# A change to a kernel

A Trainium2 kernel in raw Bass. Each change is traced through the code before it is run; then its result is given, and at the end why.

## The inputs

From the reference program:

~~~python
kernel_name = 'mk_adj_resnorm_d2_adj_r2_101dca'
_drawn_inputs = setup_inputs
def setup_inputs(seed: int=0):
    np.random.seed(seed)
    _w = jnp.asarray
    def _rec_inputs():
        import jax
        import jax.numpy as jnp
        _gk = jax.random.key(seed)
        x = -0.0003929 + 0.9999 * jax.random.normal(jax.random.fold_in(_gk, 1), (8, 1024, 256), jnp.float32)
        _a = jax.random.bernoulli(jax.random.fold_in(_gk, 2), 0.015625, (8, 1024, 1024))
        _a = jnp.logical_or(_a, jnp.swapaxes(_a, -1, -2))
        _a = jnp.logical_or(_a, jnp.eye(1024, dtype=bool))
        _af = _a.astype(jnp.float32)
        _af = _af * jax.random.uniform(jax.random.fold_in(_gk, 3), (8, 1024, 1024), jnp.float32, 0.05, 1)
        adj = _af
        return (x, adj)
    x, adj = _rec_inputs()
    def _L0_gnn_setup():
        import jax, jax.numpy as jnp
        import numpy as np
        EPS = 1e-06
        key = jax.random.key(seed)
        k1, k2, k3 = jax.random.split(key, 3)
        B, N, F, O = (8, 2048, 256, 256)
        x = jax.random.normal(k1, (B, N, F), dtype=jnp.float32)
        adj = jax.random.uniform(k2, (B, N, N), dtype=jnp.float32)
        W = jax.random.normal(k3, (O, 2 * F), dtype=jnp.float32) * (1.0 / np.sqrt(2 * F))
        return {'x': x, 'adj': adj, 'W': W}
    _L0_gnn_all = _L0_gnn_setup()
    _L0_gnn_in = {k: v for k, v in _L0_gnn_all.items() if k in ('W',)}
    del _L0_gnn_all
    def _L1_gnn_setup():
        import jax, jax.numpy as jnp
        import numpy as np
        N = 4096
        F = 256
        C = 256
        key = jax.random.key(seed)
        k1, k2, k3 = jax.random.split(key, 3)
        X = jax.random.normal(k1, (1, N, F), dtype=jnp.float32)
        A = jax.random.uniform(k2, (1, N, N), dtype=jnp.float32)
        kernel = jax.random.normal(k3, (F, C), dtype=jnp.float32) * (1.0 / np.sqrt(F))
        bias = jnp.zeros((C,), dtype=jnp.float32)
        return {'X': X, 'A': A, 'kernel': kernel, 'bias': bias}
    _L1_gnn_all = _L1_gnn_setup()
    _L1_gnn_in = {k: v for k, v in _L1_gnn_all.items() if k in ('kernel', 'bias')}
    del _L1_gnn_all
    return {'x': x, 'adj': adj, 'L0_gnn_W': _L0_gnn_in['W'], 'L1_gnn_kernel': _L1_gnn_in['kernel'], 'L1_gnn_bias': _L1_gnn_in['bias']}
def setup_inputs(seed=0):
    import zlib
    import numpy as np
    out = dict(_drawn_inputs(seed))
    spreads = {'L1_gnn_bias': (0.0, 0.1)}
    factors = {}
    for name, (base, spread) in spreads.items():
        noise = np.random.default_rng([zlib.crc32(name.encode()), seed]).standard_normal(out[name].shape)
        drawn = base * np.exp(spread * noise) if base else spread * noise
        out[name] = jnp.asarray(drawn.astype(out[name].dtype))
    for name, factor in factors.items():
        out[name] = (out[name] * factor).astype(out[name].dtype)
    return out
~~~

## The kernel

This version passes the check below.

~~~python
import concourse.bass as bass
from concourse import mybir
from contextlib import ExitStack
F32 = mybir.dt.float32
F32R = mybir.dt.float32r
ALU = mybir.AluOpType
ACT = mybir.ActivationFunctionType
P = 128
B, N, F = 8, 1024, 256
T = N // P
FT = F // P
H = 2
NH = N // H
TH = T // H
CH = 4
JC = T // CH
NB = 4
NR = 4
XP = 2
WARM = 14
LINE = 128
HALF = LINE // 8
PART = (slice(0, NH // 2), slice(NH // 2, NH))
DEG_EPS = 1e-6
LN_EPS = 1e-5
def gnn_two_layers(nc, adjT, adjN, x, xT, w, k, bias, out):
    ctx = ExitStack()
    with ctx:
        def sb(name, shape, dt=F32, align=32):
            return ctx.enter_context(nc.sbuf_tensor(name, shape, dt, align_bytes=align))
        def sem(name):
            return ctx.enter_context(nc.semaphore(name))
        raw = sb("adj_raw", [P, H, T, NH], F32, LINE)
        a_hi = sb("adj_hi", [P, H * T * NH], F32R, LINE)
        a_lo = sb("adj_lo", [P, H * T * NH], F32R, LINE)
        x_hi = sb("x_hi", [P, T, F], F32R, LINE)
        x_lo = sb("x_lo", [P, T, F], F32R, LINE)
        xt_hi = sb("xt_hi", [P, T, FT, P], F32R, LINE)
        xt_lo = sb("xt_lo", [P, T, FT, P], F32R, LINE)
        gath_hi = sb("gath_hi", [P, FT, N], F32R, LINE)
        gath_lo = sb("gath_lo", [P, FT, N], F32R, LINE)
        x1s_hi = sb("x1s_hi", [P, T, F], F32R, LINE)
        x1s_lo = sb("x1s_lo", [P, T, F], F32R, LINE)
        x_sb = sb("x_sb", [P, T, F])
        xt_raw = sb("xt_raw", [P, T, FT, P])
        x1 = sb("x1", [P, T, F])
        nat = sb("adj_nat", [P, NR, N])
        diag = sb("adj_diag", [P, T, P])
        pad = sb("pad", [P, HALF], F32, LINE)
        w_hi = sb("w_hi", [P, FT, 2 * F], F32R)
        w_lo = sb("w_lo", [P, FT, 2 * F], F32R)
        k_hi = sb("k_hi", [P, FT, F], F32R)
        k_lo = sb("k_lo", [P, FT, F], F32R)
        bias_sb = sb("bias_sb", [P, F])
        u1 = sb("u1", [P, 2, F])
        ident = sb("ident", [P, 1, P])
        deg = sb("deg", [P, T])
        deg_c = sb("deg_c", [P, TH])
        rdeg = sb("rdeg", [P, TH])
        stats = sb("stats", [P, TH, 6])
        smean = sb("smean", [P, TH])
        dmean = sb("dmean", [P, TH])
        dmean2 = sb("dmean2", [P, TH])
        cv = sb("cv", [P, TH])
        v = sb("rs_value", [P, 2 * TH])
        s = sb("rs_root", [P, 2 * TH])
        r = sb("rs_recip", [P, 2 * TH])
        c = sb("rs_corr", [P, 2 * TH])
        d = sb("rs_sum", [P, 2 * TH])
        dh = sb("dh", [P, H, 2 * TH])
        rstd1 = sb("rstd1", [P, TH])
        nb = sb("nb", [P, TH])
        w_raw = x1[:, 0:2 * FT, :].rearrange("p (f o) c -> p f (o c)", f=FT)
        k_raw = u1
        ring_a = ctx.enter_context(nc.psum_tensor("ring_a", [P, NB, 512], F32))
        ring_b = ctx.enter_context(nc.psum_tensor("ring_b", [P, NB, 512], F32))
        w_loaded, k_loaded, bias_loaded = sem("w_loaded"), sem("k_loaded"), sem("bias_loaded")
        xt0_loaded = [sem(f"xt0_loaded{i}") for i in range(XP)]
        xt_loaded = sem("xt_loaded")
        x_first_loaded = [sem(f"x_first_loaded{h}") for h in range(H)]
        raw_first_loaded = [sem(f"raw_first_loaded{i}") for i in range(CH)]
        x_loaded = [sem(f"x_loaded{h}") for h in range(H)]
        raw_loaded = [[sem(f"raw_loaded{h}{i}") for i in range(CH)] for h in range(H)]
        nat_loaded = [sem(f"nat_loaded{i}") for i in range(NR)]
        x1_free = [sem(f"x1_free{h}") for h in range(H)]
        warm_ready = sem("warm_ready")
        ident_zero, ident_done = sem("ident_zero"), sem("ident_done")
        w_hi_done, w_lo_done = sem("w_hi_done"), sem("w_lo_done")
        k_hi_done, k_lo_done = sem("k_hi_done"), sem("k_lo_done")
        x_first_hi, x_first_lo = sem("x_first_hi"), sem("x_first_lo")
        adj_first_hi, adj_first_lo = sem("adj_first_hi"), sem("adj_first_lo")
        x_hi_done, x_lo_done = sem("x_hi_done"), sem("x_lo_done")
        xt_hi_done, xt_lo_done = sem("xt_hi_done"), sem("xt_lo_done")
        adj_hi_done, adj_lo_done = sem("adj_hi_done"), sem("adj_lo_done")
        diag_ready = sem("diag_ready")
        diag_hi_done, diag_lo_done = sem("diag_hi_done"), sem("diag_lo_done")
        deg_done, deg_read = sem("deg_done"), sem("deg_read")
        deg_clamped, rdeg_done = sem("deg_clamped"), sem("rdeg_done")
        agg_done, agg_hi_done, agg_lo_done = sem("agg_done"), sem("agg_hi_done"), sem("agg_lo_done")
        proj0_done, proj0_scaled, proj0_read = sem("proj0_done"), sem("proj0_scaled"), sem("proj0_read")
        resid0_done = sem("resid0_done")
        stats_done = sem("stats_done")
        dmean_done, dmean2_done = sem("dmean_done"), sem("dmean2_done")
        var_ready = sem("var_ready")
        root_done = sem("root_done")
        recip_done, corr_done, sum_done = sem("recip_done"), sem("corr_done"), sem("sum_done")
        rstd_done, nb_done = sem("rstd_done"), sem("nb_done")
        x1_done = sem("x1_done")
        x1s_hi_done, x1s_lo_done = sem("x1s_hi_done"), sem("x1s_lo_done")
        g_done, g_hi_done, g_lo_done = sem("g_done"), sem("g_hi_done"), sem("g_lo_done")
        proj1_done, proj1_read = sem("proj1_done"), sem("proj1_read")
        resid1_done = sem("resid1_done")
        out_done = sem("out_done")
        last_out_done = sem("last_out_done")
        block = ctx.enter_context(nc.Block())
        def xt_pieces(t, first, end):
            return t[:, first * T // XP:end * T // XP, :, :].rearrange("p t f c -> p (t f c)")
        def xt_source(n, first, end):
            return xT[n, first:end].rearrange("q p m -> p q m")
        def xt_target(first, end):
            return xt_pieces(xt_raw, first, end).rearrange("p (q m) -> p q m", q=end - first)
        def x_half(t, h):
            return t[:, h * TH:(h + 1) * TH, :]
        def adj_block(t, h, j, i0, n):
            at = (h * T + j) * NH + i0
            return t[:, at:at + n]
        def adj_chunk(t, h, i):
            at = (h * T + i * JC) * NH
            return t[:, at:at + JC * NH]
        def raw_chunk(h, i):
            return raw[:, h, i * JC:(i + 1) * JC, :].rearrange("p j m -> p (j m)")
        def adj_diagonal(t, h):
            step = NH + P
            at = h * T * NH + h * TH * NH
            back = 0 if h == 0 else TH * step - TH * NH
            flat = t[:, at - back:at - back + TH * step]
            return flat.rearrange("p (q m) -> p q m", m=step)[:, :, back:back + P]
        def x_pair(t, i):
            return t[:, i * JC:(i + 1) * JC, :]
        def gath(t, n):
            h, f = n // FT, n % FT
            return t[:, f, h * NH:(h + 1) * NH]
        def last_g1(f, i):
            return ring_b[:, FT + f, 0:NH // 2] if i == 0 else ring_a[:, 2 + f, 0:NH // 2]
        def proj1_bank(t):
            return ring_a[:, t % NB, 0:F]
        def last_proj1_bank(t):
            return ring_a[:, t % NB, 0:F] if t % NB < 2 else ring_b[:, t % NB - 2, 0:F]
        @block.sync
        def _(sp):
            def load_adj(n, h, chunks=range(CH)):
                for i in chunks:
                    sp.dma_start(raw[:, h, i * JC:(i + 1) * JC, :],
                                 adjT[n, h, :, i * JC:(i + 1) * JC, :]).then_inc(raw_loaded[h][i], 16)
            def load_x(n, h):
                sp.dma_start(x_half(x_sb, h), x_half(x[n], h)).then_inc(x_loaded[h], 16)
            def load_rows(n, t):
                i = t % NR
                sp.dma_start(nat[:, i, :], adjN[n, :, t, :]).then_inc(nat_loaded[i], 16)
            def store(b, h):
                sp.wait_ge(out_done, b * H + h + 1)
                sp.dma_start(x_half(out[b], h), x_half(x1, h)).then_inc(x1_free[h], 16)
            for i in range(CH):
                loaded = x_first_loaded[i // 2] if i % 2 == 0 else x_loaded[i // 2]
                sp.dma_start(x_pair(x_sb, i), x_pair(x[0], i)).then_inc(loaded, 16)
                sp.dma_start(raw[:, 0, JC * i, :], adjT[0, 0, :, JC * i, :]).then_inc(raw_first_loaded[i], 16)
                sp.dma_start(raw[:, 0, JC * i + 1, :],
                             adjT[0, 0, :, JC * i + 1, :]).then_inc(raw_loaded[0][i], 16)
            sp.dma_start(w_raw, w).then_inc(w_loaded, 16)
            sp.dma_start(xt_target(0, 1), xt_source(0, 0, 1)).then_inc(xt0_loaded[0], 16)
            load_rows(0, 0)
            load_adj(0, 1)
            for t in range(1, NR):
                load_rows(0, t)
            sp.dma_start(xt_target(1, XP), xt_source(0, 1, XP)).then_inc(xt0_loaded[1], 16)
            sp.dma_start(k_raw[:], k).then_inc(k_loaded, 16)
            sp.dma_start(bias_sb[:], bias).then_inc(bias_loaded, 16)
            for t in range(NR, T):
                sp.wait_ge(deg_done, t - NR + 1)
                load_rows(0, t)
            def batch(b, more, first=False):
                for h in range(H):
                    sp.wait_ge(diag_ready, b * H + h + 1)
                    load_adj(b + 1, h)
                if first:
                    sp.wait_ge(xt_lo_done, XP)
                    sp.dma_start(xt_target(0, XP), xt_source(1, 0, XP)).then_inc(xt_loaded, 16)
                else:
                    store(b - 1, 1)
                for h in range(H):
                    sp.wait_ge(resid0_done, b * (T // 2) + TH // 2 * (h + 1))
                    load_x(b + 1, h)
                for t in range(NR):
                    sp.wait_ge(deg_done, b * T + NR + t + 1)
                    load_rows(b + 1, t)
                if more:
                    sp.wait_ge(xt_lo_done, b * XP + 2 * XP)
                    sp.dma_start(xt_target(0, XP), xt_source(b + 2, 0, XP)).then_inc(xt_loaded, 16)
                store(b, 0)
                for t in range(NR, T):
                    sp.wait_ge(deg_done, b * T + T + t - NR + 1)
                    load_rows(b + 1, t)
            batch(0, True, True)
            with sp.Fori(1, B - 2) as b:
                batch(b, True)
            batch(B - 2, False)
            store(B - 2, 1)
            store(B - 1, 0)
            for first, ready, n in ((T - 2, last_out_done, 1), (TH, out_done, B * H)):
                sp.wait_ge(ready, n)
                sp.dma_start(out[B - 1, :, first:first + 2, :],
                             x1[:, first:first + 2, :]).then_inc(x1_free[1], 16)
            for h in range(H):
                sp.wait_ge(x1_free[h], 16 * (B + 1 + h))
        @block.gpsimd
        def _(pool):
            nc.gpsimd.memset(ident[:], 0.0).then_inc(ident_zero, 1)
            pool.wait_ge(ident_zero, 1)
            nc.gpsimd.affine_select(out=ident[:, 0, :], in_=ident[:, 0, :], compare_op=ALU.not_equal,
                                    fill=1.0, base=0, pattern=[[-1, P]],
                                    channel_multiplier=1).then_inc(ident_done, 1)
        @block.scalar
        def _(act):
            def copy(o, i):
                return nc.scalar.activation(o, i, ACT.Copy)
            def split_adj(n, h, i):
                act.wait_ge(raw_loaded[h][i], 16 * (n + 1))
                copy(adj_chunk(a_hi, h, i), raw_chunk(h, i)).then_inc(adj_hi_done, 1)
            def split_x(n, h):
                act.wait_ge(x_loaded[h], 16 * (n + 1))
                copy(x_half(x_hi, h), x_half(x_sb, h)).then_inc(x_hi_done, 1)
            def split_xt(i):
                copy(xt_pieces(xt_hi, i, i + 1), xt_pieces(xt_raw, i, i + 1)).then_inc(xt_hi_done, 1)
            def degree(n, t):
                act.wait_ge(nat_loaded[t % NR], 16 * (n * (T // NR) + t // NR + 1))
                nc.scalar.activation(nat[:, t % NR, :], nat[:, t % NR, :], ACT.Copy,
                                     accum_out=deg[:, t:t + 1]).then_inc(deg_done, 1)
            def read_agg(b, n):
                act.wait_ge(agg_done, b * 4 + n + 1)
                copy(gath(gath_hi, n), ring_b[:, n, :]).then_inc(agg_hi_done, 1)
            def read_g(b, n):
                act.wait_ge(g_done, b * 4 + n + 1)
                copy(gath(gath_hi, n), ring_b[:, n, :]).then_inc(g_hi_done, 1)
            def read_last_g1(b, n, f, i):
                act.wait_ge(g_done, b * 4 + n + 1)
                copy(gath(gath_hi, FT + f)[:, PART[i]], last_g1(f, i)).then_inc(g_hi_done, 1)
            def root(b, step, m):
                act.wait_ge(var_ready, b * 4 + step + 1)
                nc.scalar.activation(s[:, 0:m], v[:, 0:m], ACT.Sqrt, scale=0.25).then_inc(root_done, 1)
            def scale_proj0(b, h, tiles=range(TH)):
                act.wait_ge(rdeg_done, b * H + h + 1)
                act.wait_ge(x1_free[h], 16 * (b + 1))
                for q in tiles:
                    t = h * TH + q
                    act.wait_ge(proj0_done, b * T + t + 1)
                    nc.scalar.activation(x1[:, t, :], ring_a[:, t % NB, F:2 * F], ACT.Copy,
                                         scale=rdeg[:, q:q + 1]).then_inc(proj0_scaled, 1)
            def norm0(b, h):
                act.wait_ge(nb_done, b * 4 + h + 1)
                def round_x1s(q):
                    t = h * TH + q
                    act.wait_ge(x1_done, b * T + t + 1)
                    nc.scalar.activation(x1s_hi[:, t, :], x1[:, t, :], ACT.Copy,
                                         scale=dh[:, h, q:q + 1]).then_inc(x1s_hi_done, 1)
                for q in range(TH):
                    t = h * TH + q
                    nc.scalar.activation(x1[:, t, :], x1[:, t, :], ACT.Identity,
                                         scale=dh[:, h, TH + q:TH + q + 1],
                                         bias=nb[:, q:q + 1]).then_inc(x1_done, 1)
                    if q > 0:
                        round_x1s(q - 1)
                round_x1s(TH - 1)
            def norm1(b, h, tiles=range(TH)):
                act.wait_ge(nb_done, b * 4 + H + h + 1)
                for q in tiles:
                    t = h * TH + q
                    last = nc.scalar.activation(x1[:, t, :], x1[:, t, :], ACT.Identity,
                                                scale=rstd1[:, q:q + 1], bias=nb[:, q:q + 1])
                last.then_inc(out_done, 1)
            def diagonal(b, h):
                act.wait_ge(agg_done, b * 4 + FT * (h + 1))
                act.wait_ge(diag_ready, b * H + h + 1)
                copy(adj_diagonal(a_hi, h), diag[:, h * TH:(h + 1) * TH, :]).then_inc(diag_hi_done, 1)
            def batch(b, more, first=False):
                if first:
                    scale_proj0(b, 0)
                    act.wait_ge(xt0_loaded[1], 16)
                    split_xt(1)
                    read_agg(b, 2)
                    act.wait_ge(k_loaded, 16)
                    copy(k_hi[:], k_raw[:]).then_inc(k_hi_done, 1)
                    for t in range(NR, T - 1):
                        degree(b, t)
                    read_agg(b, 3)
                else:
                    scale_proj0(b, 0, [0])
                    degree(b, T - 2)
                    scale_proj0(b, 0, [1])
                    degree(b, T - 1)
                    scale_proj0(b, 0, [2, 3])
                    norm1(b - 1, 1)
                    read_agg(b, 2)
                root(b, 0, 2 * TH)
                if first:
                    degree(b, T - 1)
                else:
                    read_agg(b, 3)
                norm0(b, 0)
                scale_proj0(b, 1)
                diagonal(b, 1)
                root(b, 1, 2 * TH)
                norm0(b, 1)
                if not more:
                    finish(b)
                    return
                for h in range(H):
                    act.wait_ge(agg_done, b * 4 + 4)
                    split_x(b + 1, h)
                act.wait_ge(xt_loaded, 16 * (b + 1))
                act.wait_ge(proj0_done, b * T + T)
                for i in range(XP):
                    split_xt(i)
                read_g(b, 0)
                read_g(b, 1)
                split_adj(b + 1, 0, 0)
                split_adj(b + 1, 0, 1)
                read_g(b, 2)
                split_adj(b + 1, 0, 2)
                split_adj(b + 1, 0, 3)
                read_g(b, 3)
                split_adj(b + 1, 1, 0)
                root(b, 2, TH)
                for i in range(1, CH):
                    split_adj(b + 1, 1, i)
                norm1(b, 0)
                act.wait_ge(deg_read, b * H + H)
                for t in range(NR):
                    degree(b + 1, t)
                read_agg(b + 1, 0)
                read_agg(b + 1, 1)
                diagonal(b + 1, 0)
                for t in range(NR, T - 2):
                    degree(b + 1, t)
                root(b, 3, TH)
            def finish(b):
                read_g(b, 0)
                read_g(b, 1)
                read_last_g1(b, 2, 0, 0)
                read_last_g1(b, 3, 1, 0)
                read_last_g1(b, 4, 0, 1)
                root(b, 2, TH)
                read_last_g1(b, 5, 1, 1)
                norm1(b, 0)
                root(b, 3, TH)
                norm1(b, 1, range(TH // 2))
            nc.scalar.preload_act_table(ACT.Sqrt)
            for i in range(CH):
                act.wait_ge(x_first_loaded[i // 2] if i % 2 == 0 else x_loaded[i // 2], 16)
                copy(x_pair(x_hi, i), x_pair(x_sb, i)).then_inc(x_first_hi if i % 2 == 0 else x_hi_done, 1)
                act.wait_ge(raw_first_loaded[i], 16)
                copy(adj_block(a_hi, 0, JC * i, 0, NH), raw[:, 0, JC * i, :]).then_inc(adj_first_hi, 1)
                act.wait_ge(raw_loaded[0][i], 16)
                copy(adj_block(a_hi, 0, JC * i + 1, 0, NH), raw[:, 0, JC * i + 1, :]).then_inc(adj_hi_done, 1)
            act.wait_ge(w_loaded, 16)
            copy(w_hi[:], w_raw).then_inc(w_hi_done, 1)
            act.wait_ge(xt0_loaded[0], 16)
            split_xt(0)
            for n in range(FT):
                read_agg(0, n)
            degree(0, 0)
            for i in range(CH):
                split_adj(0, 1, i)
            diagonal(0, 0)
            for t in range(1, NR):
                degree(0, t)
            batch(0, True, True)
            with act.Fori(1, B - 1) as b:
                batch(b, True)
            batch(B - 1, False)
        @block.vector
        def _(dve):
            def minus(o, a, hi):
                return nc.vector.tensor_tensor(o, a, hi.bitcast(F32), ALU.subtract)
            def split_adj(n, h, i):
                dve.wait_ge(adj_hi_done, n * H * CH + h * CH + i + 1)
                minus(adj_chunk(a_lo, h, i), raw_chunk(h, i), adj_chunk(a_hi, h, i)).then_inc(adj_lo_done, 1)
            def add_identity(h):
                flat = raw[:, :, :, :].rearrange("p h j m -> p (h j m)")
                nc.vector.tensor_tensor(diag[:, h * TH:(h + 1) * TH, :], adj_diagonal(flat, h),
                                        ident[:, :, :].to_broadcast([P, TH, P]),
                                        ALU.add).then_inc(diag_ready, 1)
            def split_x(n, h):
                dve.wait_ge(x_hi_done, n * H + h + 1)
                minus(x_half(x_lo, h), x_half(x_sb, h), x_half(x_hi, h)).then_inc(x_lo_done, 1)
            def split_xt(n, i):
                dve.wait_ge(xt_hi_done, n * XP + i + 1)
                minus(xt_pieces(xt_lo, i, i + 1), xt_pieces(xt_raw, i, i + 1),
                      xt_pieces(xt_hi, i, i + 1)).then_inc(xt_lo_done, 1)
            def read_agg(b, n):
                dve.wait_ge(agg_hi_done, b * 4 + n + 1)
                minus(gath(gath_lo, n), ring_b[:, n, :], gath(gath_hi, n)).then_inc(agg_lo_done, 1)
            def read_g(b, n):
                dve.wait_ge(g_hi_done, b * 4 + n + 1)
                minus(gath(gath_lo, n), ring_b[:, n, :], gath(gath_hi, n)).then_inc(g_lo_done, 1)
            def read_last_g1(b, n, f, i):
                dve.wait_ge(g_hi_done, b * 4 + n + 1)
                minus(gath(gath_lo, FT + f)[:, PART[i]], last_g1(f, i),
                      gath(gath_hi, FT + f)[:, PART[i]]).then_inc(g_lo_done, 1)
            def inverse_degrees(b, h):
                half = b * H + h + 1
                dve.wait_ge(deg_done, b * T + TH * (h + 1))
                nc.vector.tensor_scalar(deg_c[:], deg[:, h * TH:(h + 1) * TH], DEG_EPS, None,
                                        ALU.max).then_inc(deg_clamped, 1)
                nc.vector.tensor_scalar(v[:, 0:TH], deg[:, h * TH:(h + 1) * TH], 1.0, None,
                                        ALU.add).then_inc(deg_read, 1)
                dve.wait_ge(deg_clamped, half)
                nc.vector.reciprocal(rdeg[:], deg_c[:]).then_inc(rdeg_done, 1)
            def add_layer0(b, h, pairs=range(0, TH, 2)):
                for q in pairs:
                    t = h * TH + q
                    for o in range(2):
                        dve.wait_ge(proj0_scaled, b * T + t + o + 1)
                        nc.vector.tensor_tensor(x1[:, t + o, :], ring_a[:, (t + o) % NB, 0:F],
                                                x1[:, t + o, :], ALU.add).then_inc(proj0_read, 1)
                    dve.wait_ge(proj0_read, b * T + t + 2)
                    nc.vector.scalar_tensor_tensor(
                        x1[:, t:t + 2, :], x1[:, t:t + 2, :], 0.0, x_sb[:, t:t + 2, :],
                        ALU.max, ALU.add).then_inc(resid0_done, 1)
                    dve.wait_ge(resid0_done, b * (T // 2) + t // 2 + 1)
                    for o in range(2):
                        last = nc.vector.bn_stats(stats[:, q + o, :], x1[:, t + o, :])
                    if q == TH - 2:
                        last.then_inc(stats_done, 1)
            def add_pair(b, h, q, bank=proj1_bank):
                t = h * TH + q
                for o in range(2):
                    dve.wait_ge(proj1_done, b * T + t + o + 1)
                    nc.vector.scalar_tensor_tensor(
                        u1[:, o, :], bank(t + o), dh[:, h, q + o:q + o + 1],
                        bias_sb[:], ALU.mult, ALU.add).then_inc(proj1_read, 1)
                dve.wait_ge(proj1_read, b * T + t + 2 + T)
                nc.vector.scalar_tensor_tensor(
                    x1[:, t:t + 2, :], u1[:, :, :], 0.0, x1[:, t:t + 2, :],
                    ALU.max, ALU.add).then_inc(resid1_done, 1)
            def stats_pair(b, h, q):
                t = h * TH + q
                dve.wait_ge(resid1_done, b * (T // 2) + t // 2 + 1)
                for o in range(2):
                    last = nc.vector.bn_stats(stats[:, q + o, :], x1[:, t + o, :])
                if q == TH - 2:
                    last.then_inc(stats_done, 1)
            def add_layer1(b, h):
                for q in range(0, TH, 2):
                    add_pair(b, h, q)
                    stats_pair(b, h, q)
            def variances(b, step, at):
                n = b * 4 + step + 1
                even_mean, even_cv, odd_mean, odd_cv = (stats[:, :, i] for i in (1, 2, 4, 5))
                dve.wait_ge(stats_done, n)
                nc.vector.tensor_tensor(dmean[:], even_mean, odd_mean, ALU.subtract).then_inc(dmean_done, 1)
                nc.vector.tensor_tensor(smean[:], even_mean, odd_mean, ALU.add)
                nc.vector.scalar_tensor_tensor(cv[:], even_cv, F * LN_EPS, odd_cv, ALU.add, ALU.add)
                dve.wait_ge(dmean_done, n)
                nc.vector.scalar_tensor_tensor(dmean2[:], dmean[:], 0.25, dmean[:],
                                               ALU.mult, ALU.mult).then_inc(dmean2_done, 1)
                dve.wait_ge(dmean2_done, n)
                nc.vector.scalar_tensor_tensor(v[:, at:at + TH], cv[:], 1.0 / F, dmean2[:],
                                               ALU.mult, ALU.add).then_inc(var_ready, 1)
            def inverse_roots(b, step, m, o, std):
                n = b * 4 + step + 1
                dve.wait_ge(root_done, n)
                nc.vector.reciprocal(r[:, 0:m], s[:, 0:m]).then_inc(recip_done, 1)
                dve.wait_ge(recip_done, n)
                nc.vector.scalar_tensor_tensor(c[:, 0:m], v[:, 0:m], 0.25, r[:, 0:m],
                                               ALU.mult, ALU.mult).then_inc(corr_done, 1)
                dve.wait_ge(corr_done, n)
                nc.vector.tensor_tensor(d[:, 0:m], s[:, 0:m], c[:, 0:m], ALU.add).then_inc(sum_done, 1)
                dve.wait_ge(sum_done, n)
                nc.vector.reciprocal(o, d[:, 0:m]).then_inc(rstd_done, 1)
                dve.wait_ge(rstd_done, n)
                nc.vector.scalar_tensor_tensor(nb[:], smean[:], -0.5, std,
                                               ALU.mult, ALU.mult).then_inc(nb_done, 1)
            def lower_x1s(b, h, tiles=range(TH)):
                for q in tiles:
                    t = h * TH + q
                    dve.wait_ge(x1s_hi_done, b * T + t + 1)
                    nc.vector.scalar_tensor_tensor(
                        x1s_lo[:, t, :], x1[:, t, :], dh[:, h, q:q + 1],
                        x1s_hi[:, t, :].bitcast(F32), ALU.mult, ALU.subtract).then_inc(x1s_lo_done, 1)
            def diagonal(b, h):
                dve.wait_ge(diag_hi_done, b * H + h + 1)
                minus(adj_diagonal(a_lo, h), diag[:, h * TH:(h + 1) * TH, :],
                      adj_diagonal(a_hi, h)).then_inc(diag_lo_done, 1)
            def batch(b, more, first=False):
                inverse_degrees(b, 0)
                if first:
                    add_layer0(b, 0, [0])
                    split_xt(0, 1)
                    read_agg(b, 2)
                    add_layer0(b, 0, [2])
                else:
                    add_layer0(b, 0)
                variances(b, 0, TH)
                read_agg(b, 3 if first else 2)
                inverse_roots(b, 0, 2 * TH, dh[:, 0, :], dh[:, 0, TH:2 * TH])
                if not first:
                    read_agg(b, 3)
                lower_x1s(b, 0)
                inverse_degrees(b, 1)
                add_layer0(b, 1)
                variances(b, 1, TH)
                inverse_roots(b, 1, 2 * TH, dh[:, 1, :], dh[:, 1, TH:2 * TH])
                lower_x1s(b, 1)
                diagonal(b, 1)
                if first:
                    dve.wait_ge(k_hi_done, 1)
                    minus(k_lo[:], k_raw[:], k_hi[:]).then_inc(k_lo_done, 1)
                    dve.wait_ge(bias_loaded, 16)
                if not more:
                    finish(b)
                    return
                for h in range(H):
                    split_x(b + 1, h)
                for i in range(XP):
                    split_xt(b + 1, i)
                read_g(b, 0)
                read_g(b, 1)
                split_adj(b + 1, 0, 0)
                split_adj(b + 1, 0, 1)
                read_g(b, 2)
                split_adj(b + 1, 0, 2)
                split_adj(b + 1, 0, 3)
                add_identity(0)
                add_layer1(b, 0)
                read_g(b, 3)
                variances(b, 2, 0)
                split_adj(b + 1, 1, 0)
                inverse_roots(b, 2, TH, rstd1[:], rstd1[:])
                for i in range(1, CH):
                    split_adj(b + 1, 1, i)
                add_identity(1)
                add_layer1(b, 1)
                variances(b, 3, 0)
                read_agg(b + 1, 0)
                read_agg(b + 1, 1)
                inverse_roots(b, 3, TH, rstd1[:], rstd1[:])
                diagonal(b + 1, 0)
            def finish(b):
                read_g(b, 0)
                read_g(b, 1)
                read_last_g1(b, 2, 0, 0)
                add_pair(b, 0, 0, last_proj1_bank)
                stats_pair(b, 0, 0)
                add_pair(b, 0, 2, last_proj1_bank)
                read_last_g1(b, 3, 1, 0)
                stats_pair(b, 0, 2)
                variances(b, 2, 0)
                read_last_g1(b, 4, 0, 1)
                inverse_roots(b, 2, TH, rstd1[:], rstd1[:])
                read_last_g1(b, 5, 1, 1)
                for q in range(0, TH, 2):
                    add_pair(b, 1, q, last_proj1_bank)
                    stats_pair(b, 1, q)
                variances(b, 3, 0)
                inverse_roots(b, 3, TH, rstd1[:], rstd1[:])
                dve.wait_ge(nb_done, b * 4 + 4)
                for q in range(TH // 2, TH):
                    last = nc.vector.tensor_scalar(x1[:, TH + q, :], x1[:, TH + q, :],
                                                   rstd1[:, q:q + 1], nb[:, q:q + 1],
                                                   ALU.mult, ALU.add)
                last.then_inc(last_out_done, 1)
            nc.vector.memset(x1s_hi[:, 0, :].bitcast(F32), 1.0).then_inc(warm_ready, 1)
            nc.vector.memset(rdeg[:], 0.0).then_inc(proj1_read, T)
            nc.vector.memset(stats[:], 0.0).then_inc(x1_free[0], 16)
            nc.vector.memset(nb[:], 0.0).then_inc(x1_free[1], 16)
            for i in range(CH):
                dve.wait_ge(x_first_hi if i % 2 == 0 else x_hi_done, i // 2 + 1)
                minus(x_pair(x_lo, i), x_pair(x_sb, i),
                      x_pair(x_hi, i)).then_inc(x_first_lo if i % 2 == 0 else x_lo_done, 1)
                dve.wait_ge(adj_first_hi, i + 1)
                minus(adj_block(a_lo, 0, JC * i, 0, NH), raw[:, 0, JC * i, :],
                      adj_block(a_hi, 0, JC * i, 0, NH)).then_inc(adj_first_lo, 1)
                dve.wait_ge(adj_hi_done, i + 1)
                minus(adj_block(a_lo, 0, JC * i + 1, 0, NH), raw[:, 0, JC * i + 1, :],
                      adj_block(a_hi, 0, JC * i + 1, 0, NH)).then_inc(adj_lo_done, 1)
            dve.wait_ge(ident_done, 1)
            add_identity(0)
            dve.wait_ge(w_hi_done, 1)
            minus(w_lo[:], w_raw, w_hi[:]).then_inc(w_lo_done, 1)
            split_xt(0, 0)
            for n in range(FT):
                read_agg(0, n)
            for i in range(CH):
                split_adj(0, 1, i)
            diagonal(0, 0)
            add_identity(1)
            batch(0, True, True)
            with dve.Fori(1, B - 1) as b:
                batch(b, True)
            batch(B - 1, False)
        @block.tensor
        def _(pe):
            def product(o, parts, first=True, final=True):
                for i, (lhi, llo, rhi, rlo) in enumerate(parts):
                    last_part = final and i == len(parts) - 1
                    nc.tensor.matmul(o, lhi, rhi, start=(first and i == 0), stop=False)
                    nc.tensor.matmul(o, lhi, rlo, start=False, stop=False)
                    last = nc.tensor.matmul(o, llo, rhi, start=False, stop=last_part)
                return last
            def spread(o, hi, lo, h, f, j, rows=slice(0, NH)):
                cols = slice(f * P, (f + 1) * P)
                i0, n = rows.start, rows.stop - rows.start
                return product(o, [(hi[:, j, cols], lo[:, j, cols], adj_block(a_hi, h, j, i0, n),
                                    adj_block(a_lo, h, j, i0, n))], j == 0, j == T - 1)
            def gather_first(b, sources):
                for j in sources:
                    if j % JC == 0:
                        pe.wait_ge(adj_lo_done, b * H * CH + j // JC + 1)
                    if j % TH == 0:
                        pe.wait_ge(x_lo_done, b * H + j // TH + 1)
                    for f in range(FT):
                        last = spread(ring_b[:, f, :], x_hi, x_lo, 0, f, j)
                        if j == T - 1:
                            last.then_inc(agg_done, 1)
            def gather_start():
                pe.wait_ge(warm_ready, 1)
                for _ in range(WARM):
                    nc.tensor.matmul(ring_a[:, 0, 0:F], x1s_hi[:, 0, 0:P], x1s_hi[:, 0, :],
                                     start=True, stop=True)
                pe.wait_ge(x_first_hi, 1)
                pe.wait_ge(adj_first_hi, 1)
                for f in range(FT):
                    nc.tensor.matmul(ring_b[:, f, :], x_hi[:, 0, f * P:(f + 1) * P],
                                     adj_block(a_hi, 0, 0, 0, NH), start=True, stop=False)
                pe.wait_ge(x_first_lo, 1)
                for f in range(FT):
                    nc.tensor.matmul(ring_b[:, f, :], x_lo[:, 0, f * P:(f + 1) * P],
                                     adj_block(a_hi, 0, 0, 0, NH), start=False, stop=False)
                pe.wait_ge(adj_first_lo, 1)
                for f in range(FT):
                    nc.tensor.matmul(ring_b[:, f, :], x_hi[:, 0, f * P:(f + 1) * P],
                                     adj_block(a_lo, 0, 0, 0, NH), start=False, stop=False)
                for j in range(1, T):
                    pe.wait_ge(adj_first_lo if j % JC == 0 else adj_lo_done, j // JC + 1)
                    if j % JC == 0:
                        pe.wait_ge(x_first_lo if j % TH == 0 else x_lo_done, j // TH + 1)
                    for f in range(FT):
                        last = spread(ring_b[:, f, :], x_hi, x_lo, 0, f, j)
                        if j == T - 1:
                            last.then_inc(agg_done, 1)
            def gather_second(b, f):
                for j in range(T):
                    if f == 0 and j % JC == 0:
                        pe.wait_ge(adj_lo_done, b * H * CH + CH + j // JC + 1)
                    last = spread(ring_b[:, FT + f, :], x_hi, x_lo, 1, f, j)
                last.then_inc(agg_done, 1)
            def project_x(t):
                product(ring_a[:, t % NB, 0:F],
                        [(xt_hi[:, t, f, :], xt_lo[:, t, f, :], w_hi[:, f, 0:F], w_lo[:, f, 0:F])
                         for f in range(FT)])
            def project_gathered(t):
                cols = slice(t * P, (t + 1) * P)
                product(ring_a[:, t % NB, F:2 * F],
                        [(gath_hi[:, f, cols], gath_lo[:, f, cols], w_hi[:, f, F:2 * F], w_lo[:, f, F:2 * F])
                         for f in range(FT)]).then_inc(proj0_done, 1)
            def propagate(b, h, f, sources):
                for j in sources:
                    if h == 0 and f == 0:
                        pe.wait_ge(x1s_lo_done, b * T + j + 1)
                    last = spread(ring_b[:, FT * h + f, :], x1s_hi, x1s_lo, h, f, j)
                if sources[-1] == T - 1:
                    last.then_inc(g_done, 1)
            def propagate_last(f, i, sources):
                for j in sources:
                    last = spread(last_g1(f, i), x1s_hi, x1s_lo, 1, f, j, PART[i])
                if sources[-1] == T - 1:
                    last.then_inc(g_done, 1)
            def project1(t, bank=proj1_bank):
                cols = slice(t * P, (t + 1) * P)
                product(bank(t), [(gath_hi[:, f, cols], gath_lo[:, f, cols], k_hi[:, f, :], k_lo[:, f, :])
                                  for f in range(FT)]).then_inc(proj1_done, 1)
            def batch(b, more, first=False):
                if first:
                    pe.wait_ge(w_lo_done, 1)
                    pe.wait_ge(xt_lo_done, 1)
                    for t in range(TH):
                        project_x(t)
                    pe.wait_ge(agg_lo_done, 2)
                    for t in range(TH):
                        project_gathered(t)
                    gather_second(b, 0)
                else:
                    gather_second(b, 0)
                    pe.wait_ge(xt_lo_done, b * XP + 1)
                    pe.wait_ge(agg_lo_done, b * 4 + 2)
                    for t in range(TH):
                        pe.wait_ge(proj1_read, b * T + TH + t + 1)
                        project_x(t)
                        project_gathered(t)
                gather_second(b, 1)
                pe.wait_ge(xt_lo_done, b * XP + 2)
                for t in range(TH, T):
                    pe.wait_ge(proj0_read, b * T + t - TH + 1)
                    project_x(t)
                pe.wait_ge(agg_lo_done, b * 4 + 4)
                for t in range(TH, T):
                    project_gathered(t)
                pe.wait_ge(diag_lo_done, b * H + 1)
                if not more:
                    finish(b)
                    return
                for h in range(H):
                    for f in range(FT):
                        propagate(b, h, f, range(TH))
                for f in range(FT):
                    propagate(b, 0, f, range(TH, T))
                pe.wait_ge(diag_lo_done, b * H + 2)
                propagate(b, 1, 0, range(TH, T))
                pe.wait_ge(k_lo_done, 1)
                pe.wait_ge(g_lo_done, b * 4 + 2)
                for t in range(TH):
                    pe.wait_ge(proj0_read, b * T + TH + t + 1)
                    project1(t)
                propagate(b, 1, 1, range(TH, T))
                gather_first(b + 1, range(TH))
                pe.wait_ge(g_lo_done, b * 4 + 4)
                for t in range(TH, T):
                    pe.wait_ge(proj1_read, b * T + t - TH + 1 + T)
                    project1(t)
                gather_first(b + 1, range(TH, T))
            def finish(b):
                for f in range(FT):
                    propagate(b, 0, f, range(TH))
                for f in range(FT):
                    propagate_last(f, 0, range(TH))
                pe.wait_ge(proj0_read, b * T + T)
                for f in range(FT):
                    propagate_last(f, 1, range(TH))
                for f in range(FT):
                    propagate(b, 0, f, range(TH, T))
                pe.wait_ge(diag_lo_done, b * H + 2)
                propagate_last(0, 0, range(TH, T))
                pe.wait_ge(g_lo_done, b * 4 + 2)
                for t in range(TH):
                    project1(t, last_proj1_bank)
                propagate_last(1, 0, range(TH, T))
                for f in range(FT):
                    propagate_last(f, 1, range(TH, T))
                for i in range(2):
                    pe.wait_ge(g_lo_done, b * 4 + 4 + 2 * i)
                    for t in range(TH + 2 * i, TH + 2 * i + 2):
                        pe.wait_ge(proj1_read, b * T + t - TH + 1 + T)
                        project1(t, last_proj1_bank)
            gather_start()
            batch(0, True, True)
            with pe.Fori(1, B - 1) as b:
                batch(b, True)
            batch(B - 1, False)
def kernel(x, adj, L0_gnn_W, L1_gnn_kernel, L1_gnn_bias):
    import numpy as np
    import concourse.bacc as bacc
    from concourse.bass_utils import run_bass_kernel_spmd
    x, adj, w, k, bias = (np.asarray(a) for a in (x, adj, L0_gnn_W, L1_gnn_kernel, L1_gnn_bias))
    arrays = {
        "adjT": adj.reshape(B, H, NH, T, P).transpose(0, 1, 4, 3, 2),
        "adjN": adj.reshape(B, T, P, N).transpose(0, 2, 1, 3),
        "x": x.reshape(B, T, P, F).transpose(0, 2, 1, 3),
        "xT": x.reshape(B, XP, T // XP, P, FT, P).transpose(0, 1, 5, 2, 4, 3).reshape(B, XP, P, T // XP * FT * P),
        "w": w.reshape(F, 2, FT, P).transpose(3, 2, 1, 0).reshape(P, FT, 2 * F),
        "k": k.reshape(FT, P, F).transpose(1, 0, 2),
        "bias": np.broadcast_to(bias, (P, F)),
    }
    arrays = {name: np.ascontiguousarray(a) for name, a in arrays.items()}
    nc = bacc.Bacc("TRN2", target_bir_lowering=False, num_devices=1, dynamic_dma_scratch_size=1024)
    ins = [nc.dram_tensor(name, a.shape, F32, kind="ExternalInput").ap() for name, a in arrays.items()]
    out = nc.dram_tensor("out", (B, P, T, F), F32, kind="ExternalOutput").ap()
    gnn_two_layers(nc, *ins, out)
    result = run_bass_kernel_spmd(nc, [arrays], core_ids=[0]).results[0]["out"]
    return result.transpose(0, 2, 1, 3).reshape(B, N, F)
~~~

## The check

Each version is built for the chip and then run in the instruction-level simulator with its race detector on. The run must end, and the outputs must be finite and agree with the reference within bounds. A version can fail by a data race, a semaphore race, a deadlock, NaN or inf, wrong values, a read of memory that it has not written, or a refusal by the build. The simulator fills memory that was never written with NaN and refuses most reads of bytes that still belong to an earlier tile.

## Change 1, to the kernel above

~~~diff
--- before.py
+++ after.py
@@ -70,6 +70,9 @@
         dh = sb("dh", [P, H, 2 * TH])
         rstd1 = sb("rstd1", [P, TH])
         nb = sb("nb", [P, TH])
+        moments = sb("moments", [P, TH, 2])
+        u_last = nat[:, 0, :].rearrange("p (q c) -> p q c", q=TH)
+        base_last = nat[:, 1:1 + H, :].rearrange("p h (q c) -> p (h q) c", q=TH)
         w_raw = x1[:, 0:2 * FT, :].rearrange("p (f o) c -> p f (o c)", f=FT)
         k_raw = u1
         ring_a = ctx.enter_context(nc.psum_tensor("ring_a", [P, NB, 512], F32))
@@ -112,6 +115,8 @@
         resid1_done = sem("resid1_done")
         out_done = sem("out_done")
         last_out_done = sem("last_out_done")
+        last_stats_done, last_moments_done = sem("last_stats_done"), sem("last_moments_done")
+        base_done = sem("base_done")
         block = ctx.enter_context(nc.Block())
         def xt_pieces(t, first, end):
             return t[:, first * T // XP:end * T // XP, :, :].rearrange("p t f c -> p (t f c)")
@@ -206,10 +211,8 @@
             batch(B - 2, False)
             store(B - 2, 1)
             store(B - 1, 0)
-            for first, ready, n in ((T - 2, last_out_done, 1), (TH, out_done, B * H)):
-                sp.wait_ge(ready, n)
-                sp.dma_start(out[B - 1, :, first:first + 2, :],
-                             x1[:, first:first + 2, :]).then_inc(x1_free[1], 16)
+            sp.wait_ge(last_out_done, 1)
+            sp.dma_start(out[B - 1, :, T - 2:T, :], x1[:, T - 2:T, :]).then_inc(x1_free[1], 16)
             for h in range(H):
                 sp.wait_ge(x1_free[h], 16 * (B + 1 + h))
         @block.gpsimd
@@ -219,6 +222,16 @@
             nc.gpsimd.affine_select(out=ident[:, 0, :], in_=ident[:, 0, :], compare_op=ALU.not_equal,
                                     fill=1.0, base=0, pattern=[[-1, P]],
                                     channel_multiplier=1).then_inc(ident_done, 1)
+            pool.wait_ge(bias_loaded, 16)
+            pool.wait_ge(deg_done, B * T)
+            for t in range(T):
+                pool.wait_ge(x1_done, (B - 1) * T + t + 1)
+                nc.gpsimd.tensor_tensor(base_last[:, t, :], x1[:, t, :], bias_sb[:], ALU.add).then_inc(base_done, 1)
+            for t in range(0, T, 2):
+                q = t % TH
+                pool.wait_ge(proj1_read, (B - 1) * T + t + 2 + T)
+                nc.gpsimd.tensor_tensor(x1[:, t:t + 2, :], u_last[:, q:q + 2, :], x1[:, t:t + 2, :],
+                                        ALU.max).then_inc(resid1_done, 1)
         @block.scalar
         def _(act):
             def copy(o, i):
@@ -353,6 +366,8 @@
                 norm1(b, 0)
                 root(b, 3, TH)
                 norm1(b, 1, range(TH // 2))
+                act.wait_ge(out_done, B * H)
+                act.dma_start(out[B - 1, :, TH:TH + 2, :], x1[:, TH:TH + 2, :]).then_inc(x1_free[1], 16)
             nc.scalar.preload_act_table(ACT.Sqrt)
             for i in range(CH):
                 act.wait_ge(x_first_loaded[i // 2] if i % 2 == 0 else x_loaded[i // 2], 16)
@@ -442,6 +457,22 @@
                 nc.vector.scalar_tensor_tensor(
                     x1[:, t:t + 2, :], u1[:, :, :], 0.0, x1[:, t:t + 2, :],
                     ALU.max, ALU.add).then_inc(resid1_done, 1)
+            def add_last(b, h, q):
+                t = h * TH + q
+                dve.wait_ge(base_done, t + 2)
+                for o in range(2):
+                    dve.wait_ge(proj1_done, b * T + t + o + 1)
+                    nc.vector.scalar_tensor_tensor(
+                        u_last[:, q + o, :], last_proj1_bank(t + o), dh[:, h, q + o:q + o + 1],
+                        base_last[:, t + o, :], ALU.mult, ALU.add).then_inc(proj1_read, 1)
+            def last_moments(b, q):
+                t = TH + q
+                dve.wait_ge(resid1_done, b * (T // 2) + t // 2 + 1)
+                for o in range(2):
+                    nc.vector.bn_stats(stats[:, q + o, :], x1[:, t + o, :]).then_inc(last_stats_done, 1)
+                for o in range(2):
+                    dve.wait_ge(last_stats_done, q + o + 1)
+                    nc.vector.bn_aggr(moments[:, q + o, :], stats[:, q + o, :]).then_inc(last_moments_done, 1)
             def stats_pair(b, h, q):
                 t = h * TH + q
                 dve.wait_ge(resid1_done, b * (T // 2) + t // 2 + 1)
@@ -466,7 +497,7 @@
                 dve.wait_ge(dmean2_done, n)
                 nc.vector.scalar_tensor_tensor(v[:, at:at + TH], cv[:], 1.0 / F, dmean2[:],
                                                ALU.mult, ALU.add).then_inc(var_ready, 1)
-            def inverse_roots(b, step, m, o, std):
+            def root_steps(b, step, m, o):
                 n = b * 4 + step + 1
                 dve.wait_ge(root_done, n)
                 nc.vector.reciprocal(r[:, 0:m], s[:, 0:m]).then_inc(recip_done, 1)
@@ -477,6 +508,9 @@
                 nc.vector.tensor_tensor(d[:, 0:m], s[:, 0:m], c[:, 0:m], ALU.add).then_inc(sum_done, 1)
                 dve.wait_ge(sum_done, n)
                 nc.vector.reciprocal(o, d[:, 0:m]).then_inc(rstd_done, 1)
+            def inverse_roots(b, step, m, o, std):
+                n = b * 4 + step + 1
+                root_steps(b, step, m, o)
                 dve.wait_ge(rstd_done, n)
                 nc.vector.scalar_tensor_tensor(nb[:], smean[:], -0.5, std,
                                                ALU.mult, ALU.mult).then_inc(nb_done, 1)
@@ -549,9 +583,9 @@
                 read_g(b, 0)
                 read_g(b, 1)
                 read_last_g1(b, 2, 0, 0)
-                add_pair(b, 0, 0, last_proj1_bank)
+                add_last(b, 0, 0)
+                add_last(b, 0, 2)
                 stats_pair(b, 0, 0)
-                add_pair(b, 0, 2, last_proj1_bank)
                 read_last_g1(b, 3, 1, 0)
                 stats_pair(b, 0, 2)
                 variances(b, 2, 0)
@@ -559,15 +593,19 @@
                 inverse_roots(b, 2, TH, rstd1[:], rstd1[:])
                 read_last_g1(b, 5, 1, 1)
                 for q in range(0, TH, 2):
-                    add_pair(b, 1, q, last_proj1_bank)
-                    stats_pair(b, 1, q)
-                variances(b, 3, 0)
-                inverse_roots(b, 3, TH, rstd1[:], rstd1[:])
-                dve.wait_ge(nb_done, b * 4 + 4)
+                    add_last(b, 1, q)
+                for q in range(0, TH, 2):
+                    last_moments(b, q)
+                dve.wait_ge(last_moments_done, TH)
+                nc.vector.tensor_scalar(v[:, 0:TH], moments[:, :, 1], LN_EPS, None, ALU.add).then_inc(var_ready, 1)
+                root_steps(b, 3, TH, rstd1[:])
+                dve.wait_ge(rstd_done, b * 4 + 4)
+                nc.vector.scalar_tensor_tensor(nb[:, 0:TH // 2], moments[:, 0:TH // 2, 0], -1.0, rstd1[:, 0:TH // 2],
+                                               ALU.mult, ALU.mult).then_inc(nb_done, 1)
                 for q in range(TH // 2, TH):
                     last = nc.vector.tensor_scalar(x1[:, TH + q, :], x1[:, TH + q, :],
-                                                   rstd1[:, q:q + 1], nb[:, q:q + 1],
-                                                   ALU.mult, ALU.add)
+                                                   moments[:, q, 0:1], rstd1[:, q:q + 1],
+                                                   ALU.subtract, ALU.mult)
                 last.then_inc(last_out_done, 1)
             nc.vector.memset(x1s_hi[:, 0, :].bitcast(F32), 1.0).then_inc(warm_ready, 1)
             nc.vector.memset(rdeg[:], 0.0).then_inc(proj1_read, T)
~~~

### Trace

1. Hunks in order.
 - Allocations: `moments` [P,4,2]; `u_last` is `nat` slot 0 viewed as [P,4,256]; `base_last` is `nat` slots 1 and 2 viewed as [P,8,256].
 - Semaphores: `last_stats_done`, `last_moments_done`, `base_done`.
 - SP: the store of tiles 4–5 leaves the SP queue; the store of tiles 6–7 stays.
 - Pool: eight adds write `base_last`, then four `max` instructions write `x1` and raise `resid1_done`.
 - ACT: waits for `out_done` 16, then stores tiles 4–5, raising `x1_free[1]`.
 - DVE: `add_last` and `last_moments` are new; `inverse_roots` is split into `root_steps` plus the `nb` step; `finish` uses them.

2. Space. The large buffers in bytes per partition: `raw`, `a_hi`, `a_lo` 98304; eight F32R buffers 65536; `x_sb`, `xt_raw`, `x1` 24576; `nat` 16384; `diag` 4096; `pad` 64; w pair 8192; k pair 4096; `bias_sb` 1024; `u1` 2048; `ident` 512. That is 224832. The small ones, rounded to 32, are 608, giving 225440. `moments` adds 32: 225472. The active size is 229376, and the kernel asks for `dynamic_dma_scratch_size=1024`, leaving about 228,200. About 2,700 bytes of slack remain with the 32 counted.

3. Are the views well formed? N=1024=4*256, so `(q c)` splits evenly. In `nat[:, 1:1 + H, :]` the step of h is 1024, which equals 4*256, so `(h q)` merges. Slots 0, 1 and 2 do not overlap.

4. Is `nat` free when reused? `degree` raises `deg_done` once per tile. Batch 0 gives 1+3+3+1=8; later batches give 4+2 in the previous batch and 2 in their own, also 8. The total is 64, and `pool.wait_ge(deg_done, B * T)` asks for 64. Each row load precedes the `degree` that waits for it, and the last loads are for batch 7. So no DMA or ACT access remains on `nat`. DVE writes `u_last` only after `dve.wait_ge(base_done, t + 2)`, which inherits this.

5. Pool base loop, b=7. Tile 0 waits `x1_done` 57, tile 4 waits 61, tile 7 waits 64; ACT's `norm0` raises one per tile, eight per batch. `bias_sb` is guarded by `bias_loaded` 16. Could ACT or DVE be writing `x1[:, t, :]` then? After `norm0`, only readers remain (`round_x1s`, `lower_x1s`) until the `max`. Every base element is written before its `base_done` count.

6. Does the `max` overwrite `x1` under a reader? For t=0 Pool waits `proj1_read` 56+0+2+8=66. The count starts at 8 by the memset, gains 8 per batch, so stands at 64 before batch 7; 66 means tiles 0 and 1 were read from PSUM. Those reads waited `proj1_done`, raised after PE waited for all of `x1s_lo_done` of the batch, through propagation. `x1s_lo_done` follows both `x1s_hi_done` and the DVE read. All earlier readers are finished. The Pool's own base reads are covered too: `add_last` waited for `base_done` 2. The last trip t=6 waits 72, exactly the final count.

7. Is `u_last` overwritten early? Half 1 reuses q=0..3. Before `add_last(b, 1, 0)`, DVE runs `stats_pair(b, 0, 0)` waiting `resid1_done` 29 and `stats_pair(b, 0, 2)` waiting 30. DVE supplied 28 in batches 0–6; Pool's t=0 and t=2 supply 29 and 30, after those DVE increments. Both old halves have been consumed. Pool's two increments come in order, since each core takes its instructions in order and completion needs all eight. The Trainium skill's GPSIMD page warns that consecutive Pool instructions do not synchronise different cores; here each instruction reads and writes the same partitions, so no core needs another's output.

8. Arithmetic. Formerly max(p*dh+bias, 0)+x1. Now max(p*dh+bias+x1, x1), the same apart from rounding. Operands are legal on Pool: all SBUF, none in PSUM; the skill lists max among elementwise operations GPSIMD merely does more slowly.

9. Can a cycle arise? Pool finishes all base adds once ACT ends `norm0(b, 1)`, which is before ACT's `finish` and needs nothing from Pool. PE projects tiles 0–3 on `g_lo_done` 30, raised before `add_last`. PE's tiles 4–7 need `proj1_read` 65..68, raised by half 0, and `g_lo_done` 32 and 34, raised by `read_last_g1` calls that precede half 1 on DVE. ACT's `root(b, 2, TH)` is met by `variances(b, 2, 0)`, which needs `resid1_done` 30 from Pool. The chain moves forward only.

10. PSUM. Moving `add_last(b, 0, 2)` before the statistics reads ring_b banks 0 and 1 sooner. PE's concurrent `propagate_last` writes banks 2 and 3 of either ring. Tile 6 rewrites ring_b bank 0 after `proj1_read` 67, tile 2's read. Bank access remains ordered.

11. `last_moments`. For q=0 it waits `resid1_done` 31, for q=2 32; Pool's t=4 and t=6 give them. `last_stats_done` waits are 1,2 then 3,4, matched by one increment per `bn_stats`. This supplies the semaphore the Vector engine page requires for a same-engine read after write. `last_moments_done` 4 guards `moments[:, :, 1]`. The aggregate of one six-element record gives mean and population variance, so v = var + `LN_EPS`, the same as the longhand formula with dmean/2 squared. `stats` slots for half 1 overwrite half 0's only after `variances(b, 2, 0)`, whose results were waited through `root_done`.

12. Step 3 of the norm. `var_ready` reaches 32, satisfying `root(b, 3, TH)`. `v` was last read by ACT for root 31 and by DVE before `sum_done`. `root_steps` keeps its four waits, each at 32. `rstd1` is rewritten after `root_done` 32, which ACT issues after `norm1(b, 0)`, so its readers of `rstd1` and `nb` are finished. `nb[:, 0:2]` = -mean*rstd; `nb_done` 32 lets ACT normalise tiles 4 and 5 using columns 0 and 1 only. Columns 2 and 3 stay stale: are they read? DVE's final pair uses `moments[:, q, 0:1]` and `rstd1`, computing (x-mean)*rstd. The removed `nb_done` wait is replaced by `rstd_done` 32, enough for these operands. Both pointer scalars are fp32.

13. Stores. ACT's `out_done` is one per `norm1`: 16 is the final one, and ACT waits for it before its DMA of tiles 4–5. SP covers 0–3 at 15 and 6–7 at `last_out_done` 1. `x1_free[1]`: 16 initial, 7 half stores, 2 final pieces, 160 = 16*(8+2), the last SP wait. The two final DMAs are unordered, but no wait names a value between 128 and 160. `x1_free[0]` reaches 144.

14. Weighing. Nothing found fails. The riskiest access is Pool's `max` into `x1` with DVE's reuse of `u_last`; `pool.wait_ge(proj1_read, ...)` closes the first and the two `stats_pair` waits before half 1 close the second. Residual doubt lies in Pool's operand acceptance. The forecast is a pass.

Verdict before the run: it passes the check (chance of passing: 88 in 100).

### Result

The version was refused by the build.

~~~text
AssertionError: tensor_tensor on nc.gpsimd: max with in0 dt.float32, in1 dt.float32 and out dt.float32 has no Pool-engine datapath: with a floating-point out the Pool engine runs only pow, or add, subtract and mult on floating-point inputs (neuron-cc: NCC_IBIR766 "the Pool engine only supports pow/add/subtract/mult for float TensorTensor", or NCC_IXCG966 / NCC_IXCG083 when in0 is a 32- or 64-bit integer); use nc.vector.tensor_tensor
  line 815, in kernel: gnn_two_layers(nc, *ins, out)
  line 218, in gnn_two_layers: @block.gpsimd
  line 233, in _: nc.gpsimd.tensor_tensor(x1[:, t:t + 2, :], u_last[:, q:q + 2, :], x1[:, t:t + 2, :],
~~~

## Why change 1 failed

Another version passed the same check. Against the failing version (the hunks that bear on the fault; 3 others are left out):

~~~diff
--- before.py
+++ after.py
@@ -222,16 +221,11 @@
             nc.gpsimd.affine_select(out=ident[:, 0, :], in_=ident[:, 0, :], compare_op=ALU.not_equal,
                                     fill=1.0, base=0, pattern=[[-1, P]],
                                     channel_multiplier=1).then_inc(ident_done, 1)
-            pool.wait_ge(bias_loaded, 16)
-            pool.wait_ge(deg_done, B * T)
-            for t in range(T):
-                pool.wait_ge(x1_done, (B - 1) * T + t + 1)
-                nc.gpsimd.tensor_tensor(base_last[:, t, :], x1[:, t, :], bias_sb[:], ALU.add).then_inc(base_done, 1)
-            for t in range(0, T, 2):
+            for t in range(0, T - 2, 2):
                 q = t % TH
-                pool.wait_ge(proj1_read, (B - 1) * T + t + 2 + T)
+                pool.wait_ge(relu_done, t // 2 + 1)
                 nc.gpsimd.tensor_tensor(x1[:, t:t + 2, :], u_last[:, q:q + 2, :], x1[:, t:t + 2, :],
-                                        ALU.max).then_inc(resid1_done, 1)
+                                        ALU.add).then_inc(resid1_done, 1)
         @block.scalar
         def _(act):
             def copy(o, i):
@@ -283,13 +277,18 @@
                     if q > 0:
                         round_x1s(q - 1)
                 round_x1s(TH - 1)
-            def norm1(b, h, tiles=range(TH)):
+            def relu_last(b, t):
+                q = t % TH
+                act.wait_ge(proj1_read, b * T + t + 2 + T)
+                nc.scalar.activation(u_last[:, q:q + 2, :], u_last[:, q:q + 2, :], ACT.Relu).then_inc(relu_done, 1)
+            def norm1(b, h, tiles=range(TH), final=True):
                 act.wait_ge(nb_done, b * 4 + H + h + 1)
                 for q in tiles:
                     t = h * TH + q
                     last = nc.scalar.activation(x1[:, t, :], x1[:, t, :], ACT.Identity,
                                                 scale=rstd1[:, q:q + 1], bias=nb[:, q:q + 1])
-                last.then_inc(out_done, 1)
+                if final:
+                    last.then_inc(out_done, 1)
             def diagonal(b, h):
                 act.wait_ge(agg_done, b * 4 + FT * (h + 1))
                 act.wait_ge(diag_ready, b * H + h + 1)
@@ -359,11 +358,15 @@
                 read_g(b, 0)
                 read_g(b, 1)
                 read_last_g1(b, 2, 0, 0)
+                relu_last(b, 0)
+                relu_last(b, 2)
                 read_last_g1(b, 3, 1, 0)
                 read_last_g1(b, 4, 0, 1)
                 root(b, 2, TH)
                 read_last_g1(b, 5, 1, 1)
-                norm1(b, 0)
+                norm1(b, 0, range(0, 2), False)
+                relu_last(b, 4)
+                norm1(b, 0, range(2, TH))
                 root(b, 3, TH)
                 norm1(b, 1, range(TH // 2))
                 act.wait_ge(out_done, B * H)
@@ -594,6 +599,9 @@
                 read_last_g1(b, 5, 1, 1)
                 for q in range(0, TH, 2):
                     add_last(b, 1, q)
+                dve.wait_ge(proj1_read, b * T + T + T)
+                nc.vector.scalar_tensor_tensor(x1[:, T - 2:T, :], u_last[:, TH - 2:TH, :], 0.0, x1[:, T - 2:T, :],
+                                               ALU.max, ALU.add).then_inc(last_sum_done, 1)
                 for q in range(0, TH, 2):
                     last_moments(b, q)
                 dve.wait_ge(last_moments_done, TH)
~~~

The build stops at the second loop that the change adds on the Pool queue: `nc.gpsimd.tensor_tensor(x1[:, t:t + 2, :], u_last[:, q:q + 2, :], x1[:, t:t + 2, :], ALU.max)`. `u_last` is a view of `nat`, and `nat` and `x1` take the default `F32`, so both inputs and the output are fp32. The rule comes from the message: with a floating-point output, the Pool engine's `tensor_tensor` runs only pow, or add, subtract and mult on floating-point inputs. `max` is none of these. The earlier Pool loop, which forms `base_last` with `ALU.add`, drew no complaint; the refusal comes at the first `max`, whatever the semaphores do.

The repair cures it by dividing the work differently. For tiles 0 to 5, ACT applies `ACT.Relu` to `u_last` in `relu_last`, and Pool then only adds `u_last` to `x1`. For tiles 6 and 7, a Vector `scalar_tensor_tensor` takes the maximum with 0.0 and adds `x1`. The Pool loop that formed `base_last` is gone. The hunk that changes `add_last` is not printed, but since this version passed, the bias must be added there (inferred). The value is then again max(p*dh+bias, 0)+x1, now with operations that each engine accepted in the passing build.

On a chip. The build refuses this version, so no program exists and nothing reaches a chip.

The trace in hindsight. Step 8 went wrong: "the skill lists max among elementwise operations GPSIMD merely does more slowly." The GPSIMD page's engine-selection table has "Elementwise add/mul/max on a tile" with VectorE under use and GPSIMD under don't use, about 2× slower for two inputs. That is performance advice, and it was taken as proof that the operation exists. The wording does suggest that Pool can do it, so page and message disagree for floating-point `max`; the message decides the build.

The printed lines showed `ALU.max`, two fp32 inputs and an fp32 output on `nc.gpsimd`. The kernel before the change issued no `tensor_tensor` there, so nothing in it vouched for the operation. Anyone knowing the builder's list of Pool operations could have named the refusal. Step 14 left doubt over "Pool's operand acceptance" but ranked ordering as the riskier matter.

To carry over. When a change moves a floating-point `tensor_tensor` to `nc.gpsimd`, check the ALU operation together with its dtypes against what Pool implements. By this message that is pow, or add, subtract and mult on floating-point inputs, and a speed comparison in a table does not settle it.
